# A change to a kernel

A Trainium2 kernel in raw Bass. Each change is traced through the code before it is run; then its result is given, and at the end why.

## The inputs

From the reference program:

~~~python
kernel_name = 'mk_flamingo_gated_d2_seqx_r8_b738f5'
~~~

The reference program's inputs, by name, type and shape:

~~~text
x: float32 [8, 128, 256]
ctx_2048: float32 [8, 128, 256]
mask_Bx1x2048_fk1: float32 [8, 1, 256]
g_xattn: float32 [2]
g_ffn: float32 [2]
L0_xattn_Wq: float32 [128, 128]
L0_xattn_bq: float32 [128]
L0_xattn_Wk: float32 [128, 128]
L0_xattn_bk: float32 [128]
L0_xattn_Wv: float32 [128, 128]
L0_xattn_bv: float32 [128]
L0_ffn_w1: float32 [1024, 256]
L0_ffn_b1: float32 [1024]
L0_ffn_w2: float32 [256, 1024]
L0_ffn_b2: float32 [256]
L1_ffn_router_w: float32 [256, 8]
L1_ffn_router_b: float32 [8]
L1_ffn_expert_w: float32 [8, 256, 256]
L1_ffn_expert_b: float32 [8, 256]
L1_ffn_out_w: float32 [256, 256]
L1_ffn_out_b: float32 [256]
~~~

## The kernel

This version passes the check below. Parts that the changes do not touch are left out, as marked.

~~~python
import concourse.bass as bass
import numpy as np
from concourse import mybir
from contextlib import ExitStack
def gated_cross_attention_blocks(nc, x_in, ctx_in, mask_rows, mask_cols, g_xattn, g_ffn,
                                 wq_t, bq_in, wk_t, bk_in, wv_t, bv_in,
                                 w1_t, b1_in, w2_t, b2_in,
                                 router_w, router_b, expert_w, expert_b, out_w, out_b, out):
    f32, bf16, u16, u32 = mybir.dt.float32, mybir.dt.bfloat16, mybir.dt.uint16, mybir.dt.uint32
    ALU, ACT, AX = mybir.AluOpType, mybir.ActivationFunctionType, mybir.AxisListType
    NB, T, F = x_in.shape
    P = 128
    H0, D0 = 16, T // 16
    H1, D1 = 16, F // 16
    NP = H0 // 2
    HID = w1_t.shape[1]
    HC = HID // P
    FC = F // P
    NE = router_w.shape[1]
    EPS_LN, EPS_Q = 1e-5, 1e-5
    SCALE0, SCALE1 = float(D0) ** -0.5, float(D1) ** -0.5
    ROUND = 12582912.0
    MASKED = -1e30
    NT, SLOTS = 6, 8
    NSTACK = 5
    def bf16_bits(v):
        u = int(np.float32(v).view(np.uint32))
        return (u + 0x7FFF + ((u >> 16) & 1)) >> 16
    def bf16_value(bits):
        return float(np.uint32(bits << 16).view(np.float32))
# ... lines 31 to 43 left out
    c_iota = nc.inline_tensor(np.tile(np.arange(NE, dtype=np.float32), (P, NB)), "c_iota").ap()
    qk_rows = nc.dram_tensor("qk_rows", (2, P, SLOTS, F), bf16, kind="Internal").ap()
    maxima = nc.dram_tensor("maxima", (2, 2, NP * F), bf16, kind="Internal").ap()
    mask_less_one = nc.dram_tensor("mask_less_one", (NB, F), bf16, kind="Internal").ap()
    stack = ExitStack()
    with stack:
        def sb(name, shape, dt=f32):
            return stack.enter_context(nc.sbuf_tensor(name, shape, dt))
        def sem(name):
            return stack.enter_context(nc.semaphore(name))
        PS = stack.enter_context(nc.psum_tensor("PS", [P, 8, 512], f32))
# ... lines 55 to 60 left out
        ones = sb("ones", [P, P])
# ... lines 62 to 66 left out
        bv = sb("bv", [P, P])
        w1f = sb("w1f", [P, FC, HID])
        w2f = sb("w2f", [P, HC, F])
        w1q = sb("w1q", [P, FC, HID], bf16)
        w2q = sb("w2q", [P, HC, F], bf16)
        b1 = sb("b1", [P, HID])
        b2 = sb("b2", [P, F])
        rw = sb("rw", [P, FC, NE])
        rb = sb("rb", [P, NE])
        ew = [w[:, :, :].rearrange("p a b -> p (a b)").rearrange("p (e d) -> p e d", e=NE) for w in (w1f, w2f)]
        ow = sb("ow", [P, FC, F])
        ob = sb("ob", [P, F])
        g_raw = sb("g_raw", [P, 4])
        tg = sb("tg", [P, 4])
        wsum = sb("wsum", [P, 2])
        wmean = sb("wmean", [P, 2])
        wscale = sb("wscale", [P, 2])
        mean127 = sb("mean127", [P, 2])
        xs = sb("xs", [P, NB, F])
        cs = sb("cs", [P, NB, F])
        stats = sb("stats", [P, 2, 6])
        mv = [sb(f"mv{n}", [P, NB, 2]) for n in range(4)]
        var_eps = sb("var_eps", [P, 4, NB])
        rstd = sb("rstd", [P, 4, NB])
        power = sb("power", [P, NB])
# ... lines 92 to 103 left out
        VW = 4 * (P + D0)
# ... lines 105 to 121 left out
        hs = wide[:, 0:2 * HID].rearrange("p (a h) -> p a h", a=2)
        hg = wide[:, 2 * HID:4 * HID].rearrange("p (a h) -> p a h", a=2)
        hr = sb("hr", [P, 2, HID])
# ... lines 125 to 129 left out
        KA = 3
# ... lines 131 to 135 left out
        VC = 32
# ... lines 137 to 142 left out
        xt = sb("xt", [P, NB, FC, P])
        eb = hg[:, :, :].rearrange("p a b -> p (a b)")
        logits = sb("logits", [P, NB, NE])
        top = sb("top", [P, NB, 8])
# ... lines 147 to 150 left out
        gates = sb("gates", [P, NB, NE])
        hb = hr[:, 0, :].rearrange("p (a f) -> p a f", a=2)
        he = hr[:, 1, :].rearrange("p (a f) -> p a f", a=2)
        acc = sb("acc", [P, 2, F])
        acct = sb("acct", [P, 2, FC, P])
        yo = sb("yo", [P, 2, F])
        names = """ld_x ld_x2 ld_ctx ld_ctx2 ld_qk ld_v ld_mask ld_const ld_gate ld_w ld_rest
            free_stored st_mask masks_stored setup_zero mask_ready ident_ready gate_ready tanh_ready
            zero_lower zero_upper zero_v
            wsum_done wsum_ps wscale_done w1_done w2_done w1_abs ln_x ln_mv ln_rstd ln_pool
            xn_ready qk_ps v_ps nat_ready hi_ready rest_ready mid_ready v_ready split_chain split_ready stored stacked vz_ready
            s_ps s_max m_parts m_ps m_rows m_stored m_stacked t_ps prob_ready o_ps o_read z_recip o_scaled v_evac x0_ready mv1_ready rstd1
            dve_chain
            a_round a_ps a_bf h_ps h_lin h_gelu h_scales h_round h_rps h_bf y_ps y_read x1_ready mv2 rstd2 pool_chain
            c_xn c_ps c_evac c_kz c_kza c_vaug c_s c_dif c_exp c_tps c_pt c_ops c_ot c_ots c_oread x2_ready mv3 rstd3
            d_xn d_ps d_xt d_router d_chain d_e d_gates
            e_ps e_lin e_gelu e_acc e_tps e_acct e_yps e_y e_out ld_ew ld_eb""".split()
        S = {n: sem(n) for n in names}
        block = stack.enter_context(nc.Block())
        def pair(u):
            return (u % 2) * 4 + u // 2
        def both(tile):
            return tile[:, :].rearrange("p (w t) -> p w t", w=2)
        def v_place(i):
            return 0 if i == 3 else 3
        def maxima_place(i):
            return 1 if i == 3 else 5
        LAST = NB + 4
        QUANTISE_X = {(LAST - 2, 11): 0, (LAST - 2, 12): 1, (LAST - 1, 7): 2, (LAST - 1, 8): 3, (LAST - 1, 9): 4,
                      (LAST, 10): 5, (LAST, 11): 6, (LAST, 14): 7}
        TURN_X = {(LAST - 1, 2): 0, (LAST - 1, 3): 1, (LAST - 1, 6): 2, (LAST - 1, 7): 3,
                  (LAST, 2): 4, (LAST, 3): 5, (LAST, 4): 6, (LAST, 5): 7}
        def bcast(ap1d, n):
            return ap1d.partition_broadcast(n)
        @block.sync
        def _(sp):
            def load(name, *pairs):
                for dst, src in pairs:
                    sp.dma_start(dst, src).then_inc(S[name], 16)
            load("ld_x", (xs[:, 0, :], x_in[0]))
            load("ld_qk", (wq[:, :], wq_t), (wk[:, :], wk_t),
# ... lines 192 to 204 left out
            def store_masks(b):
                if b:
                    sp.wait_ge(S["stacked"], 48 * b)
                sp.dma_start(qk_rows[1, :, NT, :].rearrange("(h d) t -> d h t", d=D0)[1:4],
                             mask_less_one[b:b + 1, :].unsqueeze(1).broadcast_to([3, H0, F])).then_inc(S["masks_stored"], 16)
            def store_parts(b):
                sp.wait_ge(S["split_ready"], b + 1)
                both = parts[:, :, :].rearrange("p n t -> p (n t)")
                dst = qk_rows.rearrange("w p k t -> p w (k t)")
                for n0, first, far in ((0, 3, 3), (3, 2, 4), (5, 1, 5)):
                    src = bass.AP(both.tensor, both.offset, [list(both.ap[0]), [far * F, 2], [1, first * F]])
                    sp.dma_start(dst[:, :, n0 * F:(n0 + first) * F], src).then_inc(S["stored"], 16)
            def load_stacks(b):
                sp.wait_ge(S["stored"], 48 * (b + 1))
                sp.wait_ge(S["masks_stored"], 16 * (b + 1))
                if b >= NSTACK:
                    sp.wait_ge(S["t_ps"], NP * (b - NSTACK + 1))
                z = b % NSTACK
                rows = qk_rows.rearrange("w (a e d) k t -> w (e d k) a t", a=NP, e=2)
                sp.dma_start(qst[:, z], rows[0]).then_inc(S["stacked"], 16)
                for e in range(2):
                    r = slice(64 * e, 64 * e + 64)
                    sp.dma_start(kst[r, z, :, e, :], rows[1, r]).then_inc(S["stacked"], 16)
            def store_maxima(b):
                sp.wait_ge(S["m_rows"], b + 1)
                if b:
                    sp.wait_ge(S["m_stacked"], 32 * b)
                sp.dma_start(maxima.rearrange("l e (a t) -> (l e a) t", a=NP), mrows[:, :, :].rearrange("k a t -> k (a t)"))\
                    .then_inc(S["m_stored"], 16)
            def load_maxima(b):
                sp.wait_ge(S["m_stored"], 16 * (b + 1))
                sp.wait_ge(S["s_ps"], 16 * (b + 1))
                for e in range(2):
                    sp.dma_start(qst[64 * e + NT:64 * e + SLOTS, b % NSTACK].rearrange("p a f -> p (a f)"), maxima[:, e, :])\
                        .then_inc(S["m_stacked"], 16)
            for i in range(NB + 3):
# ... lines 241 to 247 left out
                    store_maxima(i - 3)
                    load_maxima(i - 3)
                if i < NB:
                    load_stacks(i)
                if i == 0:
                    load("ld_const", (ident[:, :], c_ident), (src_mask[:, :, :], mask_cols),
                         (g_raw[:, 0:2], bcast(g_xattn, P)), (g_raw[:, 2:4], bcast(g_ffn, P)),
                         (causal[:, :], c_causal), (head_of[:, :], c_head), (iota_e[:, :], c_iota))
                    load("ld_v", (wv[:, :], wv_t), (bv[:, :], bcast(bv_in, P)))
                if i == 1:
                    load("ld_w", (w1f[:, :, :], w1_t.rearrange("(c p) h -> p c h", p=P)),
                         (w2f[:, :, :], w2_t.rearrange("(c p) f -> p c f", p=P)))
                if i == 2:
                    load("ld_gate", (gate_mask[:, :, :], bcast(mask_rows, P)))
                if i == 3:
                    load("ld_rest", (b1[:, :], bcast(b1_in, P)), (b2[:, :], bcast(b2_in, P)),
                         (rw[:, :, :], router_w.rearrange("(c p) e -> p c e", p=P)), (rb[:, :], bcast(router_b, P)),
                         (ow[:, :, :], out_w.rearrange("(c p) f -> p c f", p=P)), (ob[:, :], bcast(out_b, P)))
            sp.wait_ge(S["w1_done"], 3)
            sp.wait_ge(S["w2_done"], 3)
            for c in range(FC):
                sp.dma_start(ew[c], expert_w[:, c * P:(c + 1) * P, :].rearrange("e p d -> p e d"))\
                    .then_inc(S["ld_ew"], 16)
            sp.wait_ge(S["h_round"], NB)
# ... lines 272 to 277 left out
        def _(pool):
            chain = [0]
            def link(ins):
                chain[0] += 1
                ins.then_inc(S["pool_chain"], 1)
                pool.wait_ge(S["pool_chain"], chain[0])
            link(pool.memset(power[:, :], -0.5))
            def rstd_of(n, b, ready, value, done):
                pool.wait_ge(S[ready], value)
                link(pool.tensor_scalar(var_eps[:, n, b:b + 1], mv[n][:, b, 1:2], EPS_LN, None, ALU.add))
                pool.tensor_tensor(rstd[:, n, b:b + 1], var_eps[:, n, b:b + 1], power[:, 0:1], ALU.pow)\
                    .then_inc(S[done], 1)
            def split(b):
                pool.wait_ge(S["hi_ready"], b + 1)
                if b:
                    pool.wait_ge(S["stored"], 48 * b)
                pool.tensor_tensor(both(rest), both(nat), hi_parts, ALU.subtract).then_inc(S["rest_ready"], 1)
                pool.wait_ge(S["mid_ready"], b + 1)
                pool.tensor_tensor(lo_parts, both(rest), mid_parts, ALU.subtract)\
                    .then_inc(S["split_ready"], 1)
# ... lines 298 to 314 left out
            def attn_out(b):
                pool.wait_ge(S["z_recip"], b + 1)
                pool.tensor_tensor(attn[:, :], ozs[:, 0:F], recip_z[:, :], ALU.mult).then_inc(S["o_scaled"], 1)
                pool.wait_ge(S["o_scaled"], b + 1)
                if b == 0:
                    pool.wait_ge(S["gate_ready"], 1)
                link(pool.tensor_tensor(attn[:, :], attn[:, :], gate_mask[:, b, :], ALU.mult))
                pool.tensor_tensor(xs[:, b, :], xs[:, b, :], attn[:, :], ALU.add).then_inc(S["x0_ready"], 1)
# ... lines 323 to 339 left out
            def round_hidden(b):
                pool.wait_ge(S["h_scales"], b + 1)
                if b >= 2:
                    pool.wait_ge(S["h_rps"], b - 1)
                pool.tensor_scalar(hr[:, b % 2, :], hg[:, b % 2, :], amax2[:, b, 3:4], ROUND, ALU.mult, ALU.add)\
                    .then_inc(S["h_round"], 1)
# ... lines 346 to 350 left out
            def augment_v(b):
                if b >= 2:
                    pool.wait_ge(S["c_ops"], b - 1)
                pool.tensor_copy(vaug[:, b % 2, :, 0:D1], cs[:, b, :].rearrange("p (h d) -> p h d", h=H1))\
                    .then_inc(S["c_vaug"], 1)
# ... lines 356 to 358 left out
                if i >= 3:
                    rstd_of(3, i - 3, "mv3", i - 2, "rstd3")
        @block.scalar
        def _(act):
            act.wait_ge(S["setup_zero"], 1)
            for z in range(NSTACK):
                act.activation(kst[64:P, z, :, 0, :].bitcast(f32),
                               zero[64:P, 0:1].unsqueeze(2).broadcast_to([64, NP, F // 2]), ACT.Copy)\
                    .then_inc(S["zero_upper"], 1)
            def sum_magnitudes(w, src, scratch):
                act.wait_ge(S["ld_w"], 32)
                act.activation(scratch[:, :, :].rearrange("p a b -> p (a b)"), src[:, :, :].rearrange("p a b -> p (a b)"),
                               ACT.Abs, accum_out=wsum[:, w:w + 1]).then_inc(S["w1_abs"], 1)
            def evac_qk(b):
                act.wait_ge(S["qk_ps"], b + 1)
                if b:
                    act.wait_ge(S["split_ready"], b)
                act.activation(nat[:, 0:F], PS[:, 7, 0:F], ACT.Identity, bias=bq[:, 0:1]).then_inc(S["nat_ready"], 1)
                act.activation(nat[:, F:2 * F], PS[:, 7, F:2 * F], ACT.Identity, bias=bk[:, 0:1])\
                    .then_inc(S["nat_ready"], 1)
                act.wait_ge(S["nat_ready"], 2 * (b + 1))
                if b:
                    act.wait_ge(S["stored"], 48 * b)
                act.activation(hi_parts, both(nat), ACT.Copy).then_inc(S["hi_ready"], 1)
            def middle_parts(b):
                act.wait_ge(S["rest_ready"], b + 1)
                act.activation(mid_parts, both(rest), ACT.Copy).then_inc(S["mid_ready"], 1)
            def exps(b, u):
                n = NP * b + u
                act.wait_ge(S["t_ps"], n + 1)
                if n >= 4:
                    act.wait_ge(S["o_ps"], n // 2 * 2 - 2)
                bank = 2 + 2 * (u % 2)
                act.activation(prob[:, u % 4, :], PS[:, bank:bank + 2, :].rearrange("p a f -> p (a f)"),
                               ACT.Exp, scale=SCALE0).then_inc(S["prob_ready"], 1)
            def evac_maxima(b):
                act.wait_ge(S["m_ps"], b + 1)
                if b:
                    act.wait_ge(S["m_stored"], 16 * b)
                act.activation(mrows[:, :, :].rearrange("p a t -> p (a t)"),
                               PS[0:2 * H0, 7, 0:P].bitcast(bf16), ACT.Copy).then_inc(S["m_rows"], 1)
            def evac_v(b):
                act.wait_ge(S["v_ps"], b + 1)
                if b:
                    act.wait_ge(S["vz_ready"], 2 * b)
                act.activation(vsb[:, :, :].rearrange("p a o -> p (a o)"), PS[:, 7, 0:2 * P], ACT.Copy)\
                    .then_inc(S["v_evac"], 1)
            def evac_oz(b):
                act.wait_ge(S["o_ps"], 8 * (b + 1))
                if b:
                    act.wait_ge(S["o_scaled"], b)
                act.activation(ozs[:, :], PS[:, 6, :], ACT.Copy).then_inc(S["o_read"], 1)
            def evac_x(b):
                act.wait_ge(S["a_ps"], b + 1)
                act.activation(xq[:, b, :, :].rearrange("p c t -> p (c t)"), PS[:, 7, 0:F], ACT.Copy, bias=-ROUND)\
                    .then_inc(S["a_bf"], 1)
            for i in range(NB + 5):
                for u in range(NP):
                    if 4 <= i < NB + 4:
                        exps(i - 4, u)
                    if (i, u) in TURN_X:
                        evac_x(TURN_X[i, u])
                    if i < NB and u == 0:
                        evac_qk(i)
                    if i >= 5 and u == 1:
                        evac_oz(i - 5)
                    if i < NB and u == 2:
                        middle_parts(i)
                    if 3 <= i < NB + 3 and u == v_place(i):
                        evac_v(i - 3)
                    if 3 <= i < NB + 3 and u == maxima_place(i):
                        evac_maxima(i - 3)
                if i == 2:
                    act.wait_ge(S["ld_const"], 16 * 7)
                    act.activation(tg[:, :], g_raw[:, :], ACT.Tanh).then_inc(S["tanh_ready"], 1)
                if i == 3:
                    sum_magnitudes(0, w1f, hs)
                    sum_magnitudes(1, w2f, hg)
            def gelu(b):
                act.wait_ge(S["h_lin"], b + 1)
                if b >= 2:
                    act.wait_ge(S["h_round"], b - 1)
                act.activation(hg[:, b % 2, :], hs[:, b % 2, :], ACT.Gelu).then_inc(S["h_gelu"], 1)
            def evac_h(b):
                act.wait_ge(S["h_rps"], b + 1)
                if b >= 2:
                    act.wait_ge(S["y_ps"], b - 1)
                act.activation(hq[:, b % 2, :, :].rearrange("p c t -> p (c t)"),
                               PS[:, 2:4, :].rearrange("p a f -> p (a f)"), ACT.Copy, bias=-ROUND)\
                    .then_inc(S["h_bf"], 1)
            for i in range(NB + 3):
# ... lines 450 to 466 left out
            def spread_k_a(b):
                act.wait_ge(S["c_evac"], 2 * (b + 1))
                if b == 0:
                    act.wait_ge(S["t_ps"], NP * NB)
                for v in range(KA):
                    mm = act.activation(kz[:, b % 2, :, v, :], kt, ACT.Copy, scale=head_of[:, v:v + 1])
                mm.then_inc(S["c_kza"], 1)
            def exp1(b, hf):
                act.wait_ge(S["c_dif"], 2 * b + hf + 1)
                d = dif[:, b % 2, hf * NH2:(hf + 1) * NH2, :].rearrange("p h s -> p (h s)")
                act.activation(d, d, ACT.Exp, scale=SCALE1).then_inc(S["c_exp"], 1)
            def evac_p(b, hf):
                n = 2 * b + hf
                act.wait_ge(S["c_tps"], n + 1)
                if n >= 2:
                    act.wait_ge(S["c_ops"], (n - 2) // 2 + 1)
                act.activation(pt[:, hf, :, :].rearrange("p h t -> p (h t)"),
                               PS[:, 4:6, :].rearrange("p a f -> p (a f)"), ACT.Copy).then_inc(S["c_pt"], 1)
            def evac_ot(b):
                act.wait_ge(S["c_ops"], b + 1)
                if b:
                    act.wait_ge(S["c_ots"], b)
                act.activation(ot, PS[:, 6, :], ACT.Copy).then_inc(S["c_ot"], 1)
            def evac_x3(b):
                act.wait_ge(S["d_ps"], b + 1)
                act.activation(xt[:, b, :, :].rearrange("p c t -> p (c t)"), PS[:, 7, 0:F], ACT.Copy)\
                    .then_inc(S["d_xt"], 1)
# ... lines 494 to 511 left out
            def gelu_experts(n):
                act.wait_ge(S["e_lin"], n + 1)
                if n >= 2:
                    act.wait_ge(S["e_acc"], 2 * (n - 1))
                act.activation(he[:, n % 2, :], hb[:, n % 2, :], ACT.Gelu_apprx_tanh).then_inc(S["e_gelu"], 1)
            def evac_acc(b):
                act.wait_ge(S["e_tps"], b + 1)
                if b >= 2:
                    act.wait_ge(S["e_yps"], b - 1)
                act.activation(acct[:, b % 2, :, :].rearrange("p c t -> p (c t)"), PS[:, 4, 0:F], ACT.Copy)\
                    .then_inc(S["e_acct"], 1)
# ... lines 523 to 528 left out
        def _(dve):
            chain = [0]
            def link(ins):
                chain[0] += 1
                ins.then_inc(S["dve_chain"], 1)
                dve.wait_ge(S["dve_chain"], chain[0])
            def stats_of(n, b, done):
                link(dve.bn_stats(stats[:, b % 2, :], xs[:, b, :]))
                dve.bn_aggr(mv[n][:, b, :], stats[:, b % 2, :]).then_inc(S[done], 1)
            def normalise(n, b, dst):
                return dve.tensor_scalar(dst, xs[:, b, :], mv[n][:, b, 0:1], rstd[:, n, b:b + 1],
                                         ALU.subtract, ALU.mult)
# ... lines 541 to 546 left out
            def norm_x(b):
                dve.wait_ge(S["ln_rstd"], b + 1)
                if b >= 2:
                    dve.wait_ge(S["qk_ps"], b - 1)
                normalise(0, b, xn[:, b % 2, :]).then_inc(S["xn_ready"], 1)
            def row_max(b, k):
                n = 16 * b + k
                dve.wait_ge(S["s_ps"], n + 1)
                if k == 0 and b:
                    dve.wait_ge(S["m_parts"], 2 * b)
                pr, tt = k // 2, k % 2
                dve.tensor_reduce(m32[:, tt, :, pr], PS[:, k % 2, :].rearrange("p (e s) -> p e s", e=2),
                                  AX.X, ALU.max, negate=True).then_inc(S["s_max"], 1)
            def split_maxima(b):
                dve.wait_ge(S["s_max"], 16 * (b + 1))
                if b:
                    dve.wait_ge(S["m_ps"], b)
                dve.tensor_copy(mparts[:, :, 0, :, :], m32[:, :, :, :]).then_inc(S["m_parts"], 1)
                dve.wait_ge(S["m_parts"], 2 * b + 1)
                dve.tensor_tensor(mparts[:, :, 1, :, :], m32[:, :, :, :], mparts[:, :, 0, :, :], ALU.subtract)\
                    .then_inc(S["m_parts"], 1)
            def recip_sums(b):
                dve.wait_ge(S["o_read"], b + 1)
                if b:
                    dve.wait_ge(S["x0_ready"], b)
                dve.reciprocal(recip_z[:, :], ozs[:, F:2 * F]).then_inc(S["z_recip"], 1)
            def stats_x0(b):
                dve.wait_ge(S["x0_ready"], b + 1)
                stats_of(1, b, "mv1_ready")
            def weight_scales():
                dve.wait_ge(S["wsum_ps"], 1)
                link(dve.tensor_scalar(wmean[:, :], PS[:, 6, 0:2], 1.0 / (HID * F), EPS_Q, ALU.mult, ALU.max))
                dve.tensor_scalar(mean127[:, :], wmean[:, :], 1.0 / 127.0, None, ALU.mult)
                dve.reciprocal(wscale[:, :], wmean[:, :]).then_inc(S["wscale_done"], 1)
                dve.wait_ge(S["wscale_done"], 1)
            def quantise_weights(w, src, dst, done, step):
                src = src[:, :, :].rearrange("p a b -> p (a b)")
                if step:
                    dve.wait_ge(S[done], step)
                if step == 0:
                    dve.tensor_scalar(src, src, wscale[:, w:w + 1], 1.0, ALU.mult, ALU.min).then_inc(S[done], 1)
                elif step == 1:
                    dve.tensor_scalar(src, src, -1.0, ROUND, ALU.max, ALU.add).then_inc(S[done], 1)
                else:
                    dve.tensor_scalar(dst[:, :, :].rearrange("p a b -> p (a b)"), src, ROUND, None, ALU.subtract)\
                        .then_inc(S[done], 1)
            def scales(a, inv, w, b):
                link(dve.tensor_scalar(a[:, 1:2], a[:, 0:1], EPS_Q, None, ALU.max))
                dve.tensor_scalar(inv, a[:, 1:2], mean127[:, w:w + 1], None, ALU.mult)
                link(dve.reciprocal(a[:, 2:3], a[:, 1:2]))
                return dve.tensor_scalar(a[:, 3:4], a[:, 2:3], 127.0, None, ALU.mult)
            def quantise_x(b):
                dve.wait_ge(S["rstd1"], b + 1)
                if b == 0:
                    dve.wait_ge(S["split_ready"], NB)
                    dve.wait_ge(S["qk_ps"], NB)
                link(normalise(1, b, xn[:, b % 2, :]))
                link(dve.tensor_reduce(amax[:, b, 0:1], xn[:, b % 2, :], AX.X, ALU.max, apply_absolute_value=True))
                link(scales(amax[:, b, :], inv1[:, b:b + 1], 0, b))
                if b >= 2:
                    dve.wait_ge(S["a_ps"], b - 1)
                dve.tensor_scalar(xr[:, b % 2, :], xn[:, b % 2, :], amax[:, b, 3:4], ROUND, ALU.mult, ALU.add)\
                    .then_inc(S["a_round"], 1)
            dve.wait_ge(S["ld_x"], 16)
            stats_of(0, 0, "ln_mv")
            norm_x(0)
            dve.wait_ge(S["ld_mask"], 16)
            dve.tensor_scalar(mask_b[:, :], mask_f[:, :], -1.0, None, ALU.add).then_inc(S["mask_ready"], 1)
            dve.wait_ge(S["ld_x2"], 16)
            for b in range(1, NB):
                stats_of(0, b, "ln_mv")
            dve.memset(vz[:, :, :, :], 0.0).then_inc(S["zero_v"], 1)
            for i in range(NB + 5):
                if i + 1 < NB:
                    norm_x(i + 1)
                for k in range(16):
                    if 2 <= i < NB + 2:
                        row_max(i - 2, k)
                    if k == 6 and i >= 5:
                        recip_sums(i - 5)
                    if k == 10 and 4 <= i < 7:
                        quantise_weights(0, w1f, w1q, "w1_done", i - 4)
                    if k == 10 and 7 <= i < 10:
                        quantise_weights(1, w2f, w2q, "w2_done", i - 7)
                    if (i, k) in QUANTISE_X:
                        quantise_x(QUANTISE_X[i, k])
                    if k == 13 and i >= 5:
                        stats_x0(i - 5)
                if 2 <= i < NB + 2:
                    split_maxima(i - 2)
                if i == 2:
                    dve.wait_ge(S["ld_const"], 16 * 7)
                    dve.tensor_copy(ident_b[:, :], ident[:, :]).then_inc(S["ident_ready"], 1)
                    for c in range(4):
                        dve.tensor_copy(causal_b[:, c, :], causal[:, :])
                if i == 3:
                    dve.wait_ge(S["tanh_ready"], 1)
                    dve.wait_ge(S["ld_gate"], 16)
                    dve.tensor_scalar(gate_mask[:, :, :], gate_mask[:, :, :], tg[:, 0:1], None, ALU.mult)\
                        .then_inc(S["gate_ready"], 1)
                    weight_scales()
            def hidden(b):
                dve.wait_ge(S["h_ps"], b + 1)
                if b == 0:
                    dve.wait_ge(S["ld_rest"], 96)
                    dve.wait_ge(S["w1_abs"], 2)
                if b >= 2:
                    dve.wait_ge(S["h_gelu"], b - 1)
                bank = 4 * (b % 2)
                dve.scalar_tensor_tensor(out=hs[:, b % 2, :], in0=PS[:, bank:bank + 2, :].rearrange("p a f -> p (a f)"),
                                         scalar=inv1[:, b:b + 1], in1=b1[:, :], op0=ALU.mult, op1=ALU.add)\
                    .then_inc(S["h_lin"], 1)
            def hidden_scales(b):
                dve.wait_ge(S["h_gelu"], b + 1)
                link(dve.tensor_reduce(amax2[:, b, 0:1], hg[:, b % 2, :], AX.X, ALU.max, apply_absolute_value=True))
                scales(amax2[:, b, :], inv2[:, b:b + 1], 1, b).then_inc(S["h_scales"], 1)
            def ffn_out(b):
                dve.wait_ge(S["y_ps"], b + 1)
                dve.scalar_tensor_tensor(out=y_ffn[:, :], in0=PS[:, 6, 0:F], scalar=inv2[:, b:b + 1],
                                         in1=b2[:, :], op0=ALU.mult, op1=ALU.add).then_inc(S["y_read"], 1)
                dve.wait_ge(S["y_read"], b + 1)
                link(dve.scalar_tensor_tensor(out=xs[:, b, :], in0=y_ffn[:, :], scalar=tg[:, 2:3], in1=xs[:, b, :],
                                              op0=ALU.mult, op1=ALU.add))
                stats_of(2, b, "mv2")
# ... lines 671 to 677 left out
            def norm_1(b):
                dve.wait_ge(S["rstd2"], b + 1)
                if b >= 2:
                    dve.wait_ge(S["c_ps"], b - 1)
                normalise(2, b, xn[:, b % 2, :]).then_inc(S["c_xn"], 1)
            def spread_k(b):
                dve.wait_ge(S["c_evac"], 2 * (b + 1))
                if b == 0:
                    dve.wait_ge(S["t_ps"], NP * NB)
                if b >= 2:
                    dve.wait_ge(S["c_s"], 2 * (b - 1))
                for v in range(KA, NH2):
                    last = dve.tensor_scalar(kz[:, b % 2, :, v, :], kt, head_of[:, v:v + 1], None, ALU.mult)
                last.then_inc(S["c_kz"], 1)
            def less_max(b, hf):
                dve.wait_ge(S["c_s"], 2 * b + hf + 1)
                if b >= 2:
                    dve.wait_ge(S["c_tps"], 2 * (b - 2) + hf + 1)
                s = PS[:, 2 * hf:2 * hf + 2, :].rearrange("p a (h s) -> p (a h) s", h=4)
                link(dve.tensor_reduce(m1[:, b % 2, hf, :], s, AX.X, ALU.max))
                dve.tensor_tensor(dif[:, b % 2, hf * NH2:(hf + 1) * NH2, :], s,
                                  m1[:, b % 2, hf, :].unsqueeze(2).broadcast_to([P, NH2, P]), ALU.subtract)\
                    .then_inc(S["c_dif"], 1)
            def attn1_out(b):
                dve.wait_ge(S["c_ots"], b + 1)
                o = PS[:, 6, :].rearrange("p (h d) -> p h d", h=H1)
                link(dve.reciprocal(rz1[:, :], o[:, :, D1:D1 + 1].rearrange("p h d -> p (h d)")))
                dve.tensor_tensor(attn[:, :].rearrange("p (h d) -> p h d", h=H1), o[:, :, 0:D1],
                                  rz1[:, :].unsqueeze(2).broadcast_to([P, H1, D1]), ALU.mult).then_inc(S["c_oread"], 1)
                dve.wait_ge(S["c_oread"], b + 1)
                link(dve.scalar_tensor_tensor(out=xs[:, b, :], in0=attn[:, :], scalar=tg[:, 1:2], in1=xs[:, b, :],
                                              op0=ALU.mult, op1=ALU.add))
                stats_of(3, b, "mv3")
            def norm_3(b):
                dve.wait_ge(S["rstd3"], b + 1)
                if b >= 2:
                    dve.wait_ge(S["d_ps"], b - 1)
                normalise(3, b, xn3[:, b % 2, :]).then_inc(S["d_xn"], 1)
# ... lines 716 to 753 left out
            def expert_bias(n):
                dve.wait_ge(S["e_ps"], n + 1)
                if n >= 2:
                    dve.wait_ge(S["e_gelu"], n - 1)
                c = n % 4
                dve.tensor_tensor(hb[:, n % 2, :], PS[:, n % 4, :], eb[:, 512 * c:512 * (c + 1)], ALU.add)\
                    .then_inc(S["e_lin"], 1)
            def gate_experts(n):
                dve.wait_ge(S["e_gelu"], n + 1)
                b, c = n // 4, n % 4
                for e in range(2):
                    g = gates[:, b, 2 * c + e:2 * c + e + 1]
                    h = he[:, n % 2, e * F:(e + 1) * F]
                    if c == 0 and e == 0:
                        if b >= 2:
                            dve.wait_ge(S["e_tps"], b - 1)
                        dve.tensor_scalar(acc[:, b % 2, :], h, g, None, ALU.mult).then_inc(S["e_acc"], 1)
                    else:
                        dve.wait_ge(S["e_acc"], 2 * n + e)
                        dve.scalar_tensor_tensor(out=acc[:, b % 2, :], in0=h, scalar=g, in1=acc[:, b % 2, :],
                                                 op0=ALU.mult, op1=ALU.add).then_inc(S["e_acc"], 1)
            def result(b):
                dve.wait_ge(S["e_yps"], b + 1)
                if b >= 2:
                    dve.wait_ge(S["e_out"], 16 * (b - 1))
                link(dve.tensor_tensor(yo[:, b % 2, :], PS[:, 5, 0:F], ob[:, :], ALU.add))
                dve.scalar_tensor_tensor(out=yo[:, b % 2, :], in0=yo[:, b % 2, :], scalar=tg[:, 3:4], in1=xs[:, b, :],
                                         op0=ALU.mult, op1=ALU.add).then_inc(S["e_y"], 1)
            for n in range(4 * NB + 5):
                if n < 4 * NB:
# ... lines 784 to 789 left out
        def _(pe):
            pe.wait_ge(S["ld_qk"], 64)
            pe.wait_ge(S["ld_ctx"], 16)
            def project_qk(b):
                pe.wait_ge(S["xn_ready"], b + 1)
                if b == 1:
                    pe.wait_ge(S["ld_ctx2"], 16)
                if b:
                    pe.wait_ge(S["nat_ready"], 2 * b)
                if b >= 4:
                    pe.wait_ge(S["m_rows"], b - 3)
                pe.matmul(PS[:, 7, 0:F], wq[:, :], xn[:, b % 2, :], start=True, stop=True)
                pe.matmul(PS[:, 7, F:2 * F], wk[:, :], cs[:, b, :], start=True, stop=True).then_inc(S["qk_ps"], 1)
            def project_v(b):
                pe.wait_ge(S["nat_ready"], 2 * min(b + 4, NB))
                if b == 0:
                    pe.wait_ge(S["ld_v"], 32)
                if b:
                    pe.wait_ge(S["m_rows"], b)
                for st in range(2):
                    mm = pe.matmul(PS[:, 7, st * P:(st + 1) * P], cs[:, b, st * P:(st + 1) * P], wv[:, :],
                                   start=True, stop=True)
                mm.then_inc(S["v_ps"], 1)
            def scores_for_max(b, k):
                n = 16 * b + k
                if k == 0:
                    pe.wait_ge(S["stacked"], 48 * (b + 1))
# ... lines 817 to 826 left out
            def turn_maxima(b):
                pe.wait_ge(S["m_parts"], 2 * (b + 1))
                pe.wait_ge(S["v_evac"], b + 1)
                if b == 0:
                    pe.wait_ge(S["ident_ready"], 1)
                for tt in range(2):
                    mm = pe.transpose(PS[0:2 * H0, 7, tt * 64:(tt + 1) * 64].bitcast(bf16),
                                      mparts[:, tt, :, :, :].rearrange("p a e k -> p (a e k)"), ident_b[:, :])
                mm.then_inc(S["m_ps"], 1)
            def scores_less_max(b, u):
                n = NP * b + u
                if u == 0:
                    pe.wait_ge(S["m_stacked"], 32 * (b + 1))
                if n >= 2:
                    pe.wait_ge(S["prob_ready"], n - 1)
                z, pr = b % NSTACK, pair(u)
                for st in range(2):
                    for e in range(2):
                        mm = pe.matmul(PS[:, 2 + 2 * (u % 2) + st, e * F:(e + 1) * F],
                                       kst[:, z, pr, e, st * P:(st + 1) * P], qst[:, z, pr, :], start=True, stop=True)
                mm.then_inc(S["t_ps"], 1)
            def weigh_values(b, g):
                r, st = g // 2, g % 2
                pe.wait_ge(S["prob_ready"], NP * b + 2 * r + 2)
                if g == 0:
                    pe.wait_ge(S["vz_ready"], 2 * (b + 1))
                    if b == 0:
                        pe.wait_ge(S["wscale_done"], 1)
                    if b:
                        pe.wait_ge(S["o_read"], b)
                for what in range(2):
                    for j in range(4):
                        w = vz[:, b % 2, st, :] if what == 0 else oz[:, :]
                        c0 = r * P + 32 * j
                        p = prob[:, (2 * r + j // 2) % 4, st * 2 * F + (j % 2) * F:st * 2 * F + (j % 2 + 1) * F]
                        mm = pe.matmul(PS[32 * j:32 * j + 32, 6, what * F:(what + 1) * F], w[:, c0:c0 + 32], p,
                                       start=(g == 0 and what == 0), stop=(g == 7), skip_group_check=True)
                mm.then_inc(S["o_ps"], 1)
            def turn_x(b):
                pe.wait_ge(S["a_round"], b + 1)
                if b == 0:
                    pe.wait_ge(S["m_rows"], NB)
                if b:
                    pe.wait_ge(S["a_bf"], b)
                for c in range(FC):
                    mm = pe.transpose(PS[:, 7, c * P:(c + 1) * P], xr[:, b % 2, c * P:(c + 1) * P], ident[:, :])
                mm.then_inc(S["a_ps"], 1)
            for i in range(NB + 5):
                for u in range(NP):
# ... lines 876 to 879 left out
                    if 2 <= i < NB + 2:
                        scores_for_max(i - 2, 2 * u)
                    if u >= 2 and 4 <= i < NB + 4:
                        weigh_values(i - 4, u - 2)
                    if u < 2 and i >= 5:
                        weigh_values(i - 5, u + 6)
                    if 2 <= i < NB + 2:
                        scores_for_max(i - 2, 2 * u + 1)
                    if u == v_place(i) and 3 <= i < NB + 3:
                        project_v(i - 3)
                    if u == maxima_place(i) and 3 <= i < NB + 3:
                        turn_maxima(i - 3)
                    if (i, u) in TURN_X:
                        turn_x(TURN_X[i, u])
                if i == 3:
                    pe.wait_ge(S["w1_abs"], 2)
                    pe.matmul(PS[:, 6, 0:2], ones[:, :], wsum[:, :], start=True, stop=True).then_inc(S["wsum_ps"], 1)
            def up(b):
                pe.wait_ge(S["a_bf"], b + 1)
                if b == 0:
                    pe.wait_ge(S["w1_done"], 3)
                    pe.wait_ge(S["s_max"], 16 * NB)
                if b == 1:
                    pe.wait_ge(S["prob_ready"], NP * NB)
                if b >= 2:
                    pe.wait_ge(S["h_lin"], b - 1)
                for hh in range(2):
                    for c in range(FC):
                        mm = pe.matmul(PS[:, 4 * (b % 2) + hh, :], xq[:, b, c, :], w1q[:, c, hh * 512:(hh + 1) * 512],
                                       start=(c == 0), stop=(c == FC - 1))
                mm.then_inc(S["h_ps"], 1)
            def turn_h(b):
                pe.wait_ge(S["h_round"], b + 1)
                if b == 0:
                    pe.wait_ge(S["prob_ready"], NP * NB)
                if b:
                    pe.wait_ge(S["h_bf"], b)
                for c in range(HC):
                    mm = pe.transpose(PS[:, 2 + c // 4, (c % 4) * P:(c % 4 + 1) * P], hr[:, b % 2, c * P:(c + 1) * P],
                                      ident[:, :])
                mm.then_inc(S["h_rps"], 1)
            def down(b):
                pe.wait_ge(S["h_bf"], b + 1)
                if b == 0:
                    pe.wait_ge(S["w2_done"], 3)
                    pe.wait_ge(S["o_read"], NB)
                if b:
                    pe.wait_ge(S["y_read"], b)
                for c in range(HC):
                    mm = pe.matmul(PS[:, 6, 0:F], hq[:, b % 2, c, :], w2q[:, c, :], start=(c == 0), stop=(c == HC - 1))
                mm.then_inc(S["y_ps"], 1)
# ... lines 931 to 965 left out
            def turn_p(b, hf):
                n = 2 * b + hf
                pe.wait_ge(S["c_exp"], n + 1)
                if n == 0:
                    pe.wait_ge(S["h_lin"], NB)
                if n:
                    pe.wait_ge(S["c_pt"], n)
                for h in range(NH2):
                    mm = pe.transpose(PS[:, 4 + h // 4, (h % 4) * P:(h % 4 + 1) * P], dif[:, b % 2, hf * NH2 + h, :],
                                      ident[:, :])
                mm.then_inc(S["c_tps"], 1)
# ... lines 977 to 989 left out
            def turn_o(b):
                pe.wait_ge(S["c_ot"], b + 1)
                for g in range(4):
                    mm = pe.transpose(PS[:, 6, g * P:(g + 1) * P], ot[:, g * P:(g + 1) * P], ident[:, :])
                mm.then_inc(S["c_ots"], 1)
            def turn_3(b):
                pe.wait_ge(S["d_xn"], b + 1)
                pe.wait_ge(S["c_evac"], 2 * min(b + 6, NB))
                if b:
                    pe.wait_ge(S["d_xt"], b)
                for c in range(FC):
                    mm = pe.transpose(PS[:, 7, c * P:(c + 1) * P], xn3[:, b % 2, c * P:(c + 1) * P], ident[:, :])
                mm.then_inc(S["d_ps"], 1)
            def route(b):
                pe.wait_ge(S["d_xt"], max(4, min(b + 2, NB)))
                pe.wait_ge(S["c_evac"], 2 * NB)
                for c in range(FC):
                    mm = pe.matmul(PS[:, 7, R0 + b * NE:R0 + (b + 1) * NE], xt[:, b, c, :], rw[:, c, :],
                                   start=(c == 0), stop=(c == FC - 1))
                if b == NB - 1:
                    mm.then_inc(S["d_router"], 1)
            def experts(n):
                b, q = n // 4, n % 4
                if n == 0:
                    pe.wait_ge(S["ld_ew"], 32)
                    pe.wait_ge(S["c_dif"], 2 * NB)
                if n >= 4:
                    pe.wait_ge(S["e_lin"], n - 3)
                for c in range(FC):
                    mm = pe.matmul(PS[:, q, :], xt[:, b, c, :], ew[c][:, 2 * q:2 * q + 2, :].rearrange("p e d -> p (e d)"),
                                   start=(c == 0), stop=(c == FC - 1))
                mm.then_inc(S["e_ps"], 1)
# ... lines 1022 to 1045 left out
            def turn_acc(b):
                pe.wait_ge(S["e_acc"], 8 * (b + 1))
                if b:
                    pe.wait_ge(S["e_acct"], b)
                for c in range(FC):
                    mm = pe.transpose(PS[:, 4, c * P:(c + 1) * P], acc[:, b % 2, c * P:(c + 1) * P], ident[:, :])
                mm.then_inc(S["e_tps"], 1)
            def project_out(b):
                pe.wait_ge(S["e_acct"], b + 1)
                if b:
                    pe.wait_ge(S["e_y"], b)
                for c in range(FC):
                    mm = pe.matmul(PS[:, 5, 0:F], acct[:, b % 2, c, :], ow[:, c, :], start=(c == 0), stop=(c == FC - 1))
                mm.then_inc(S["e_yps"], 1)
# ... lines 1060 to 1066 left out
def _heads_in_stack_order(n_tokens, heads):
    d = n_tokens // heads
    return [64 * jj + 32 * e + 8 * r + c for jj in range(2) for r in range(4) for e in range(2) for c in range(d)]
def kernel(**inputs):
# ... lines 1071 to 1074 left out
    NB, T, F = a["x"].shape
# ... lines 1076 to 1091 left out
    for name, v in laid.items():
        v = np.ascontiguousarray(v)
        arrays[f"in_{name}"] = v
        args.append(nc.dram_tensor(f"in_{name}", v.shape, _mybir.dt.from_np(v.dtype), kind="ExternalInput").ap())
    args.append(nc.dram_tensor("out_0", a["x"].shape, _mybir.dt.from_np(a["x"].dtype), kind="ExternalOutput").ap())
# ... lines 1097 to 1100 left out
~~~

## The check

Each version is built for the chip and then run in the instruction-level simulator with its race detector on. The run must end, and the outputs must be finite and agree with the reference within bounds. A version can fail by a data race, a semaphore race, a deadlock, NaN or inf, wrong values, a read of memory that it has not written, or a refusal by the build. The simulator fills memory that was never written with NaN and refuses most reads of bytes that still belong to an earlier tile.

## Change 1, to the kernel above

~~~diff
--- before.py
+++ after.py
@@ -254,12 +254,13 @@
                          (g_raw[:, 0:2], bcast(g_xattn, P)), (g_raw[:, 2:4], bcast(g_ffn, P)),
                          (causal[:, :], c_causal), (head_of[:, :], c_head), (iota_e[:, :], c_iota))
                     load("ld_v", (wv[:, :], wv_t), (bv[:, :], bcast(bv_in, P)))
-                if i == 1:
-                    load("ld_w", (w1f[:, :, :], w1_t.rearrange("(c p) h -> p c h", p=P)),
-                         (w2f[:, :, :], w2_t.rearrange("(c p) f -> p c f", p=P)))
-                if i == 2:
+                if i == 3:
                     load("ld_gate", (gate_mask[:, :, :], bcast(mask_rows, P)))
-                if i == 3:
+                if i == 4:
+                    load("ld_w", (w1f[:, :, :], w1_t.rearrange("(c p) h -> p c h", p=P)))
+                if i == 5:
+                    load("ld_w", (w2f[:, :, :], w2_t.rearrange("(c p) f -> p c f", p=P)))
+                if i == 6:
                     load("ld_rest", (b1[:, :], bcast(b1_in, P)), (b2[:, :], bcast(b2_in, P)),
                          (rw[:, :, :], router_w.rearrange("(c p) e -> p c e", p=P)), (rb[:, :], bcast(router_b, P)),
                          (ow[:, :, :], out_w.rearrange("(c p) f -> p c f", p=P)), (ob[:, :], bcast(out_b, P)))
@@ -365,9 +366,11 @@
                 act.activation(kst[64:P, z, :, 0, :].bitcast(f32),
                                zero[64:P, 0:1].unsqueeze(2).broadcast_to([64, NP, F // 2]), ACT.Copy)\
                     .then_inc(S["zero_upper"], 1)
-            def sum_magnitudes(w, src, scratch):
+            def sum_magnitudes(w, src):
                 act.wait_ge(S["ld_w"], 32)
-                act.activation(scratch[:, :, :].rearrange("p a b -> p (a b)"), src[:, :, :].rearrange("p a b -> p (a b)"),
+                if w:
+                    act.wait_ge(S["w1_abs"], w)
+                act.activation(hr[:, :, :].rearrange("p a b -> p (a b)"), src[:, :, :].rearrange("p a b -> p (a b)"),
                                ACT.Abs, accum_out=wsum[:, w:w + 1]).then_inc(S["w1_abs"], 1)
             def evac_qk(b):
                 act.wait_ge(S["qk_ps"], b + 1)
@@ -431,9 +434,10 @@
                 if i == 2:
                     act.wait_ge(S["ld_const"], 16 * 7)
                     act.activation(tg[:, :], g_raw[:, :], ACT.Tanh).then_inc(S["tanh_ready"], 1)
-                if i == 3:
-                    sum_magnitudes(0, w1f, hs)
-                    sum_magnitudes(1, w2f, hg)
+                if i == 6:
+                    sum_magnitudes(0, w1f)
+                if i == 7:
+                    sum_magnitudes(1, w2f)
             def gelu(b):
                 act.wait_ge(S["h_lin"], b + 1)
                 if b >= 2:
@@ -575,7 +579,7 @@
                 stats_of(1, b, "mv1_ready")
             def weight_scales():
                 dve.wait_ge(S["wsum_ps"], 1)
-                link(dve.tensor_scalar(wmean[:, :], PS[:, 6, 0:2], 1.0 / (HID * F), EPS_Q, ALU.mult, ALU.max))
+                link(dve.tensor_scalar(wmean[:, :], PS[:, 7, F:F + 2], 1.0 / (HID * F), EPS_Q, ALU.mult, ALU.max))
                 dve.tensor_scalar(mean127[:, :], wmean[:, :], 1.0 / 127.0, None, ALU.mult)
                 dve.reciprocal(wscale[:, :], wmean[:, :]).then_inc(S["wscale_done"], 1)
                 dve.wait_ge(S["wscale_done"], 1)
@@ -624,10 +628,12 @@
                         row_max(i - 2, k)
                     if k == 6 and i >= 5:
                         recip_sums(i - 5)
-                    if k == 10 and 4 <= i < 7:
-                        quantise_weights(0, w1f, w1q, "w1_done", i - 4)
-                    if k == 10 and 7 <= i < 10:
-                        quantise_weights(1, w2f, w2q, "w2_done", i - 7)
+                    if i == 8 and k == 8:
+                        weight_scales()
+                    if i == 9 and k in (4, 8, 12):
+                        quantise_weights(0, w1f, w1q, "w1_done", k // 4 - 1)
+                    if i == 10 and k in (7, 8, 9):
+                        quantise_weights(1, w2f, w2q, "w2_done", k - 7)
                     if (i, k) in QUANTISE_X:
                         quantise_x(QUANTISE_X[i, k])
                     if k == 13 and i >= 5:
@@ -639,12 +645,11 @@
                     dve.tensor_copy(ident_b[:, :], ident[:, :]).then_inc(S["ident_ready"], 1)
                     for c in range(4):
                         dve.tensor_copy(causal_b[:, c, :], causal[:, :])
-                if i == 3:
+                if i == 4:
                     dve.wait_ge(S["tanh_ready"], 1)
                     dve.wait_ge(S["ld_gate"], 16)
                     dve.tensor_scalar(gate_mask[:, :, :], gate_mask[:, :, :], tg[:, 0:1], None, ALU.mult)\
                         .then_inc(S["gate_ready"], 1)
-                    weight_scales()
             def hidden(b):
                 dve.wait_ge(S["h_ps"], b + 1)
                 if b == 0:
@@ -800,6 +805,11 @@
                     pe.wait_ge(S["m_rows"], b - 3)
                 pe.matmul(PS[:, 7, 0:F], wq[:, :], xn[:, b % 2, :], start=True, stop=True)
                 pe.matmul(PS[:, 7, F:2 * F], wk[:, :], cs[:, b, :], start=True, stop=True).then_inc(S["qk_ps"], 1)
+            def sum_over_partitions():
+                pe.wait_ge(S["w1_abs"], 2)
+                pe.wait_ge(S["nat_ready"], 2 * NB)
+                pe.wait_ge(S["m_rows"], NB - 3)
+                pe.matmul(PS[:, 7, F:F + 2], ones[:, :], wsum[:, :], start=True, stop=True).then_inc(S["wsum_ps"], 1)
             def project_v(b):
                 pe.wait_ge(S["nat_ready"], 2 * min(b + 4, NB))
                 if b == 0:
@@ -850,8 +860,6 @@
                 pe.wait_ge(S["prob_ready"], NP * b + 2 * r + 2)
                 if g == 0:
                     pe.wait_ge(S["vz_ready"], 2 * (b + 1))
-                    if b == 0:
-                        pe.wait_ge(S["wscale_done"], 1)
                     if b:
                         pe.wait_ge(S["o_read"], b)
                 for what in range(2):
@@ -891,9 +899,8 @@
                         turn_maxima(i - 3)
                     if (i, u) in TURN_X:
                         turn_x(TURN_X[i, u])
-                if i == 3:
-                    pe.wait_ge(S["w1_abs"], 2)
-                    pe.matmul(PS[:, 6, 0:2], ones[:, :], wsum[:, :], start=True, stop=True).then_inc(S["wsum_ps"], 1)
+                    if i == NB and u == 1:
+                        sum_over_partitions()
             def up(b):
                 pe.wait_ge(S["a_bf"], b + 1)
                 if b == 0:
~~~

### Trace

1. Hunks in order.
 - SP loads: `ld_gate` moves from trip 2 to 3; `ld_w` from trip 1 to two single loads in trips 4 and 5; `ld_rest` from 3 to 6.
 - ACT `sum_magnitudes`: scratch becomes `hr` instead of `hs`/`hg`, with a wait on `w1_abs` for the second call.
 - ACT loop: the two calls move from trip 3 to the ends of trips 6 and 7.
 - DVE `weight_scales`: reads `PS[:, 7, F:F + 2]` instead of `PS[:, 6, 0:2]`.
 - DVE loop: `weight_scales` moves to `i == 8 and k == 8`; `quantise_weights` moves to trips 9 and 10; `gate_mask` scaling moves to trip 4.
 - PE: new `sum_over_partitions` on bank 7, called at `i == NB`, `u == 1`; the bank 6 matmul in trip 3 goes.
 - PE `weigh_values`: loses the `wscale_done` wait.

2. Sizes. `QUANTISE_X` has targets 0 to 7, so NB = 8. `PS[:, 7, F:2 * F]` fits a 512-wide bank with F = 256, and with P = 128, FC = 2. `hr` is [P, 2, HID], that is 2·HID elements; w1f has FC·HID = 2·HID and w2f has HC·F = (HID/128)·256 = 2·HID. The flattened shapes match. The new PSUM output is columns 256 and 257 of one bank, legal for a matmul, and VectorE may read fp32 there.

3. Loads. `ld_w` still totals 32 and is only awaited at 32, so neither partial value can satisfy a wait. `ld_gate` is issued in trip 3 and awaited on DVE at the end of trip 4. The scaled `gate_mask` is first read by `attn_out(0)`, which waits `gate_ready`. `ld_rest` still reaches 96 and `hidden(0)` waits for 96. All three sets of bytes arrive before their first read.

4. `hr` as scratch. The second Abs waits `w1_abs >= 1`, so the two ACT writes to `hr` are ordered. Could Pool's `round_hidden(0)` overwrite `hr` early? It waits `h_scales`, which follows `h_gelu`, then `h_lin`; `hidden(0)` waits `w1_abs >= 2`. That chain closes it. `hb` and `he` come later still.

5. Does `sum_over_partitions` deadlock? It waits `w1_abs >= 2`, `nat_ready >= 16`, `m_rows >= 5`. `nat_ready` 16 comes from `evac_qk(7)`, ACT trip 7, u = 0. `m_rows` 5 comes from `evac_maxima(4)`, ACT trip 7, u = 5. `w1_abs` 2 comes at the end of ACT trip 7. To finish trip 7, ACT needs `exps(3, 7)`, hence `t_ps` 32. PE's own `weigh_values(3, 6)` at trip 8, u = 0 waits `prob_ready >= 32`, so those scores must already precede it on PE. `exps(3, 7)` also waits `o_ps >= 28`, met by `weigh_values(3, 3)` at trip 7, u = 5. SP reaches trip 5 on `m_rows` 3 and `split_ready` 6, both produced before ACT ends trip 6. No instruction waits forward on PE past this point.

6. Is bank 7 free when the sum is written? The last `project_qk` result is read by `evac_qk(7)`, closed by `nat_ready` 16. `turn_maxima(4)` and, through its `v_evac` wait, `project_v(4)` are consumed by `m_rows` 5. The next bank 7 write, `project_v(5)`, is at u = 3. So PE meets no ACT read.

7. Does `project_v(5)` clash with the DVE read of columns 256:258? It has no wait on `wscale_done`: it waits `nat_ready` 16 and `m_rows` 5 only, already met. On DVE, though, `row_max(6, 8)` stands before `weight_scales` in the k = 8 trip and waits `s_ps >= 16*6+8+1 = 105`. PE produces 105 in `scores_for_max(6, 8)` at u = 4, after `project_v(5)` at u = 3. The Trainium skill's TensorE page states that MATMULs start and complete in program order, so `project_v(5)` has finished before DVE reads. Its start flag over the bank clears written bits and not data (the Trainium skill's PSUM page), and columns 256 and 257 lie outside its 0:256 output. The sum survives.

8. The next bank 7 write is `turn_maxima(5)` at u = 5, with waits `m_parts >= 12` (end of DVE trip 7) and `v_evac >= 6`. Neither covers the DVE read. In front of it on PE stands `scores_for_max(6, 11)`, which refills the bank that `row_max(6, 9)` reads. The waits of `scores_for_max` are left out; that reuse of two alternating banks needs an `s_max` wait covering `row_max(6, 9)`, which DVE issues after `weight_scales` and its `wscale_done` wait. With it the transpose follows the read; no printed line shows the opposite.

9. Could ACT's `evac_v(5)`, reading bank 7 columns 0:256 after `v_ps` 6, overlap the DVE read? Nothing printed orders the two: both follow `project_v(5)`. They are two reads of different columns, so no value depends on the order and it is not a data race by access. The Trainium skill's PSUM page does warn that ScalarE and VectorE reads of one bank and quadrant collide on silicon. This stays a residual risk if the check's bank conflict counts read against read.

10. DVE trips. `w1_done` steps at trip 9, k = 4, 8, 12 give 0, 1, 2; `w2_done` at trip 10, k = 7, 8, 9 give 0, 1, 2; each step waits for its predecessor. `wscale` is complete at trip 8. The in-place writes to w1f and w2f follow ACT's reads through `w1_abs` 2, `wsum_ps` and `wscale_done`. `quantise_x(0)` at (10, 11) reads `mean127`, written in trip 8. `up(0)` and `down(0)` still wait `w1_done` and `w2_done` of 3, as does SP before refilling those buffers with expert weights.

11. The removed `wscale_done` wait in `weigh_values` guarded bank 6 columns 0:2; the sum no longer lives there, so nothing remains for it to guard. The old trip 3 matmul and its wait go together.

12. Weighing. Counts, shapes and buffer lifetimes close. The riskiest access is the DVE read of bank 7 in the midst of trip 8, closed against PE by `row_max(6, 8)` waiting for `s_ps` 105 in front and the `s_max` pacing behind. The unordered ACT read beside it is the main doubt, a read against a read. The forecast is a pass.

Verdict before the run: it passes the check (chance of passing: 69 in 100).

### Result

The version failed with a data race.

~~~text
PsumBankConflict: PSUM bank conflict (core 0): DVE READ(PS) and the earlier Activation READ(PS) both use PSUM bank 7, partitions 0-31, and nothing orders them: the earlier instruction is Activation instruction #91 and engine DVE is only synchronized with Activation instructions through #89.
Prior Instruction I-804 : ACT Activation wait:S[vz_ready]>=10 out=[dt.float32@vsb_set:[[256, 128], [1, 256]]] in=[dt.float32@PS_set+3584:[[4096, 128], [1, 256]], 0, 1, 0] func=ActivationFunctionType.Copy  update:S[v_evac]++1
Current Instruction I-1628 : DVE TensorScalarPtr wait:S[wsum_ps]>=1 out=[dt.float32@wmean_set:[[2, 128], [1, 2]]] in=[dt.float32@PS_set+3840:[[4096, 128], [1, 2]], 0.000003814697265625, 0.00001] op0=AluOpType.mult reverse0=False op1=AluOpType.max reverse1=False apply_transpose=False is_tensor_scalar_addr=False is_scalar_tensor_tensor=False is_tensor_tensor_scan=False negate_second_output=False  update:S[dve_chain]++1
~~~

## Trying a fix

Step 9 found it. I-804, Activation #91, waits `vz_ready` >= 10, so it is `evac_v(5)` at offset 3584; I-1628 is the DVE read at 3840 in `weight_scales`. Both are bank 7, and DVE knows Activation only through #89. The DVE read must wait for `v_evac` 6.

~~~diff
--- before.py
+++ after.py
@@ -580,4 +580,5 @@
             def weight_scales():
                 dve.wait_ge(S["wsum_ps"], 1)
+                dve.wait_ge(S["v_evac"], NB - 2)
                 link(dve.tensor_scalar(wmean[:, :], PS[:, 7, F:F + 2], 1.0 / (HID * F), EPS_Q, ALU.mult, ALU.max))
                 dve.tensor_scalar(mean127[:, :], wmean[:, :], 1.0 / 127.0, None, ALU.mult)
~~~

With NB = 8 the wait is for 6, the completion of `evac_v(5)`. It should not deadlock: `row_max(6, 8)` in front has already let PE pass `project_v(5)` and `weigh_values(4, 0)`, which itself waits `vz_ready` 10. The next bank 7 accesses, `turn_maxima(5)` and `evac_maxima(5)`, follow the read if, as is likely, `scores_for_max(6, 11)` waits for `s_max` 106. That left-out wait and faults hidden in trips 9 and 10 are the remaining risks. Chance of passing: 87 in 100.

The patched version passed the check.

The run confirms that the wait on `v_evac` for `NB - 2` removes the reported conflict and that the version ends within bounds; the patched version was not run on a chip. It cures the fault: 6 is exactly the count that `evac_v(5)` raises, and the sum stays in bank 7. The overlap of the two reads is given up, and `row_max(6, 9)` queues behind them. The clean run bears out that `turn_maxima(5)` follows the read; that a left-out `s_max` wait is what orders it remains inferred. Another place, not run, is `project_v(5)`, waiting for `wscale_done`, but only with `weight_scales` moved earlier, for instance to k = 7, since at k = 8 that pair would deadlock.

## Why change 1 failed

The deciding rule is in the message: two engines that use one PSUM bank and the same partitions need an order between them, reads included, even where the columns are disjoint. The waits just in front of the DVE read, `s_ps` and `wsum_ps`, were on PE's counts, and they reach ACT only as far as PE itself had waited for it. DVE's own wait on ACT at k = 6, `o_read` 4 in `recip_sums(3)`, covers `evac_oz(3)`, which ACT issues before `evac_v(5)`.

A chip is at risk too (not run): the Trainium skill's PSUM page reports that ScalarE and VectorE reads overlapping in one bank and quadrant, disjoint columns included, raise `PSUM_COLLISION` and mostly return wrong data.

The original read bank 6 in trip 3, and `weigh_values(0, 0)` waited `wscale_done` before anything refilled that bank for ACT.

The trace in hindsight. Step 9 reached the exact pair and dismissed it: "two reads of different columns, so no value depends on the order and it is not a data race by access". It assumed that a race needs a write or shared bytes. The PSUM page counts reads against reads and disjoint columns, so the missing order that step 9 itself established was already the failure. Step 12 then called it a doubt and forecast a pass.

Step 5 omits that `load_maxima(2)` waits `s_ps >= 48` and `load_stacks(5)` waits `t_ps >= 8` before the trip 5 load; this does not alter its conclusion. Step 7 recounts correctly that `project_v(5)` at u = 3 precedes the `s_ps` 105 of u = 4, and the same order lets the added wait end.

To carry over. When a PSUM result moves to a bank that another engine also evacuates, check that a semaphore chain orders every pair of accesses by different engines to that bank and quadrant, including two reads of disjoint columns; an order against PE alone does not cover ACT against DVE.
